# A change to a kernel

A Trainium2 kernel in raw Bass. Each change is traced through the code before it is run; then its result is given, and at the end why.

## The inputs

The reference program's inputs, by name, type and shape:

~~~text
x: float32 [8, 512, 512]
ctx_1024: float32 [8, 120, 512]
g_xattn: float32 [1]
g_ffn: float32 [1]
L0_xattn_Wq: float32 [512, 512]
L0_xattn_bq: float32 [512]
L0_xattn_Wk: float32 [512, 512]
L0_xattn_bk: float32 [512]
L0_xattn_Wv: float32 [512, 512]
L0_xattn_bv: float32 [512]
L0_xattn_We: float32 [8, 512, 512]
L0_xattn_be: float32 [8, 512]
L0_xattn_Wo: float32 [512, 512]
L0_xattn_bo: float32 [512]
L0_ffn_w_gate: float32 [512, 8]
L0_ffn_w_expert: float32 [512, 512]
L0_ffn_b_expert: float32 [512]
~~~

## The kernel

This version passes the check below. Parts that the changes do not touch are left out, as marked.

~~~python
from contextlib import ExitStack
import concourse.bass as bass
from concourse import mybir
F32 = mybir.dt.float32
F32R = mybir.dt.float32r
F16 = mybir.dt.float16
BF16 = mybir.dt.bfloat16
U32 = mybir.dt.uint32
ALU = mybir.AluOpType
ACT = mybir.ActivationFunctionType
AX = mybir.AxisListType
P = 128
B, S, D = 8, 512, 512
SK = 120
H, DK = 16, 32
NE = 8
CAP = 100
NT = S // P
NK = D // P
HJ = P // DK
HALF = B // 2
# ... lines 22 to 27 stand in the diff
SHIFT_UNIT = 1024.0
EPS = 1e-5
NX = 4
STACK = 3 * DK + 1
# ... lines 32 to 35 left out
def build(nc, x, ctx, g_xattn, g_ffn, Wq, bq, Wk, bk, Wv, bv, We, be, Wo, bo, w_gate, w_expert, b_expert, out):
# ... lines 37 to 41 left out
    with ExitStack() as st:
        def sb(name, shape, dt):
            return st.enter_context(nc.sbuf_tensor(name, shape, dt))
        def sem(name):
            return st.enter_context(nc.semaphore(name))
# ... lines 47 to 54 left out
        k_hi = sb("k_hi", [P, B, NK, SK], F16)
        mix_bias = sb("mix_bias", [P, D], F32)
        ident = sb("ident", [P, P], F32)
# ... lines 58 to 64 stand in the diff
        wg = sb("wg", [P, NK, NE], F32)
        wgc = sb("wgc", [P, NK, 2 * NE], F32)
        wog = sb("wog", [P, NK, 2 * NE], F32)
        cb_col = sb("cb_col", [P, 1], F32)
        route_hi = sb("route_hi", [P, 2, NK, DK], F16)
# ... lines 70 to 101 left out
        probs = sb("probs", [SK, 2, HJ, S], F32)
        attn = sb("attn", [P, NK, S], F32)
        rows = sb("rows", [CAP, NE, D], F32)
# ... lines 105 to 112 stand in the diff
            ctxT_lo = pb("ctxT_lo", [P, NK, B * SK], F16)
            k_lo = pb("k_lo", [P, B, NK, SK], F16)
            bv_bc = pb("bv_bc", [SK, D], F32)
        xn = sb("xn", [P, NT, D], F32)
        k_stack = sb("k_stack", [P, 2, HJ, NK * SK], F16)
        xnT_hi = sb("xnT_hi", [P, NK, S], F16)
        xnT_lo = sb("xnT_lo", [P, NK, S], F16)
        q_hi = sb("q_hi", [P, NK, S], F16)
        q_lo = sb("q_lo", [P, NK, S], F16)
        q_stack = sb("q_stack", [P, HJ, NK, S], F16)
        neg_max = sb("neg_max", [P, NT, NK, HJ], F32)
        shift = sb("shift", [H, S], F16)
# ... lines 125 to 147 left out
        ps = st.enter_context(nc.psum_tensor("ps", [P, 8, 512], F32))
        quad = ps[:, 0:4, :]
        num_b, den_b, g0_b, g1_b = (ps[:, i, :] for i in range(4, 8))
        pair_b = (g1_b, g0_b)
# ... lines 152 to 155 left out
        s_setv = sem("s_setv")
        s_tanh = sem("s_tanh")
        s_wt = {n: [sem(f"s_{n}{i}") for i in range(NK)] for n in ("wkT", "wvT", "wqT", "woT")}
# ... lines 159 to 166 left out
        s_bn1 = sem("s_bn1")
        s_mv1 = sem("s_mv1")
# ... lines 169 to 175 stand in the diff
        s_qhi = sem("s_qhi")
        s_qlo = sem("s_qlo")
# ... lines 178 to 181 left out
        s_sh = sem("s_sh")
        s_rq = sem("s_rq")
        s_rsk = sem("s_rsk")
        s_rsh = sem("s_rsh")
        s_sc = sem("s_sc")
        s_ex = sem("s_ex")
        s_val = sem("s_val")
        s_num = sem("s_num")
        s_rec = sem("s_rec")
        s_rhi = sem("s_rhi")
        s_rlo = sem("s_rlo")
# ... lines 193 to 198 left out
        s_x1 = sem("s_x1")
# ... lines 200 to 209 left out
        s_mgh = sem("s_mgh")
        s_mgl = sem("s_mgl")
        s_den = sem("s_den")
        s_gt = sem("s_gt")
        s_px = sem("s_px")
        s_pxe = sem("s_pxe")
# ... lines 216 to 227 left out
        s_tab = sem("s_tab")
# ... lines 229 to 251 left out
        units, made, late = [], {}, []
# ... lines 253 to 275 left out
        def turn(src_of, n, cols, rows):
            def pe(e, b):
                for i in range(n):
                    ins = e.transpose(b[0:rows, i * cols:(i + 1) * cols], src_of(i), ident[0:cols, 0:cols])
                return ins
            return pe
# ... lines 282 to 423 left out
        def first_units_over(e):
            e.wait_ge(s_pa, FIRST_ACT)
            e.wait_ge(s_pv, FIRST_DVE)
            e.wait_ge(s_kst, 16 * 2 * 3 * HJ)
# ... lines 428 to 430 left out
        def ok(b):
            return 0 <= b < B
# ... lines 433 to 441 left out
        def tail_bank_free(e, kind, i):
            n = tail_uses.index((kind, i))
            if n < 2:
                e.wait_ge(s_tab, B - 1 - n)
# ... lines 446 to 450 left out
            elif kind == "mix":
                e.wait_ge(s_x1, 4 * (B - 1) + i + 1)
            else:
                e.wait_ge(s_x2h, i + 1)
                e.wait_ge(s_x2l, i + 1)
# ... lines 456 to 469 stand in the diff
                for i in range(NK):
                    load(slots[slot_of[n]][:, i, :], w[i * P:(i + 1) * P, :], s_wt[n][i])
            load(bias_rows[0:NK, :], bq.rearrange("(t p) -> t p", p=P), s_bqk)
            load(bias_rows[NK:2 * NK, :], bk.rearrange("(t p) -> t p", p=P), s_bqk)
            load(bias_rows[2 * NK:3 * NK, :], bo.rearrange("(t p) -> t p", p=P), s_bqk)
# ... lines 475 to 489 left out
            for ex in range(NE):
# ... lines 491 to 499 left out
                load(slots[slot], w_view(We[ex]), s_raw[slot])
                if ex == 2:
# ... lines 502 to 508 stand in the diff
                    e.wait_ge(s_sc, 4 * max(0, r))
                    load(k_stack[0:3 * DK, slot, :, :], k_scratch[r + 1], s_ks[slot])
                if 1 <= r < B:
                    e.wait_ge(s_x1, 4 * r)
                    load(out_rows[r - 1], xb[:, (r - 1) % NX, :, :], s_st)
# ... lines 514 to 521 left out
                if ok(r + 1):
                    e.wait_ge(s_sc, 4 * (r + 1))
                    e.wait_ge(s_qhi, 4 * (r + 2))
                    for part, src in ((0, q_hi), (2, q_hi), (1, q_lo)):
                        if part == 1:
                            e.wait_ge(s_qlo, 4 * (r + 2))
# ... lines 528 to 536 stand in the diff
            e.wait_ge(s_st, 16 * (B - 1))
            e.wait_ge(s_ls, 16 * NT)
        @block.tensor
        def _(e):
            def mm(out_, a, b, start=True, stop=True, **kw):
                return e.matmul(out_, a, b, start=start, stop=stop, **kw)
            def prepare(_, i):
                u = units[i]
                for s_, n in u["needs"] + u["free"]:
                    e.wait_ge(s_, n)
# ... lines 547 to 550 left out
            def parts3(bank, a_hi, a_lo, b_hi, b_lo, hi_wait=None, lo_wait=None, steps_of=slice(None)):
                steps = [(a_hi(k), b(k), hi_wait, k) for k in range(NK) for b in (b_hi, b_lo)]
                steps += [(a_lo(k), b_hi(k), lo_wait, k) for k in range(NK)]
                for i, (a, b, wait, k) in list(enumerate(steps))[steps_of]:
                    if wait:
# ... lines 556 to 579 stand in the diff
                    e.wait_ge(s_set, SET + 2)
                    e.wait_ge(s_rq, 16 * STACK_DMAS * (b + 1))
                    e.wait_ge(s_rsk, len(ACT_STACKS) * (b + 1))
                    e.wait_ge(s_rsh, 16 * (b + 1))
# ... lines 584 to 590 left out
                ins.then_inc(s_sc, 1)
            def weight_sums(b, g):
                e.wait_ge(s_ex, 4 * b + g + 1)
                if g == 0:
# ... lines 595 to 597 left out
                    e.wait_ge(s_sh, b + 1)
# ... lines 599 to 603 left out
            def value_sums(b, g):
                if g:
                    e.wait_ge(s_num, 4 * b + g)
                for j in range(HJ):
                    row = slice(j * DK, (j + 1) * DK)
                    col = g * P + j * DK
                    ins = mm(num_b[row, :], v_all[:, b, col:col + DK], probs[:, g % 2, j, :])
                ins.then_inc(s_val, 1)
            def values(b, g):
                weight_sums(b, g)
                value_sums(b, g)
# ... lines 615 to 622 stand in the diff
                        for o in range(NK):
                            ins = mm(g0_b[:, k * NE:(k + 1) * NE], w_sum[:, o, k * P:(k + 1) * P],
                                     wog[:, o, NE:2 * NE], start=(o == 0), stop=(o == NK - 1))
                    ins.then_inc(s_mg, 1)
            def x2_turn(b, t):
                e.wait_ge(s_x2n, t + 1)
                tail_bank_free(e, "x2", t)
                for k in range(NK):
                    ins = e.transpose(tail_bank("x2", t)[:, k * P:(k + 1) * P], xn[:, t, k * P:(k + 1) * P],
                                      ident[:, :])
                ins.then_inc(s_x2t, 1)
            def route3(bank, part, hi, lo):
                for i, (w, a) in enumerate(((route_hi, hi), (route_lo, hi), (route_hi, lo))):
                    for k in range(NK):
# ... lines 637 to 649 stand in the diff
                e.wait_ge(s_alo, 4 * b + 4)
                e.wait_ge(s_at, 4 * b + 4)
                route3(num_b, 1, attn_hi, attn_lo).then_inc(s_pat, 1)
            def logits(b, _):
# ... lines 654 to 657 left out
            def q_steps(b, g, steps_of):
                col = slice(g * P, (g + 1) * P)
                return parts3(pair_b[g % 2], lambda k: wqT_hi[:, k, col], lambda k: wqT_lo[:, k, col],
# ... lines 661 to 670 stand in the diff
                q_steps(b, g, slice(0, 6))
            def q_end(b, g):
                q_steps(b, g, slice(6, 3 * NK)).then_inc(s_q, 1)
            def q_tile(b, g):
                q_begin(b, g)
                q_end(b, g)
            def max_scores(b, g):
                e.wait_ge(s_qhi, 4 * b + g + 1)
# ... lines 679 to 687 left out
            def spread_rden(b, g):
                bank = (den_b, num_b)[g % 2]
                e.wait_ge(s_rhi, b + 1)
# ... lines 691 to 698 stand in the diff
            def mix_steps(b, t, steps_of):
                tok = slice(t * P, (t + 1) * P)
# ... lines 701 to 707 stand in the diff
                        e.wait_ge(s_qlo, 4 * (b + 1) + t + 3)
                    else:
# ... lines 710 to 716 stand in the diff
                e.wait_ge(s_mx, 4 * b + 4)
                if ok(b - 1):
                    e.wait_ge(s_at, 4 * (b - 1) + 3)
                else:
                    for s_, n in made[("mix", 1)]:
                        e.wait_ge(s_, n)
# ... lines 723 to 727 left out
            def places(b, _):
                e.wait_ge(s_ch, b + 1)
                e.wait_ge(s_plr, b)
                if b == B - 2:
                    e.wait_ge(s_x1, 4 * (B - 1))
# ... lines 733 to 739 left out
            def table_rows(b, _):
# ... lines 741 to 747 stand in the diff
                    e.wait_ge(s_plr, B - 1)
# ... lines 749 to 751 left out
                ins.then_inc(s_tb, 1)
# ... lines 753 to 773 stand in the diff
                tail_bank_free(e, "row", x_)
                for k in range(NK):
                    ins = e.transpose(tail_bank("row", x_)[:, k * P:k * P + CAP], row_n[:, x_ % 4, k * P:(k + 1) * P],
                                      ident[0:CAP, 0:CAP])
# ... lines 778 to 784 left out
            def row_product(_, x_):
# ... lines 786 to 793 left out
                tok = slice((x_ % 4) * P, (x_ % 4 + 1) * P)
                expert3(quad[:, x_ % 4, :], lambda k: xnT_hi[:, k, tok], lambda k: xnT_lo[:, k, tok]).then_inc(s_tmm, 1)
            def last_product(_, t):
                e.wait_ge(s_x2h, t + 1)
                e.wait_ge(s_x2l, t + 1)
                e.wait_ge(s_to, t + 5)
# ... lines 800 to 806 stand in the diff
                (mix_high, 0, 0), (mix_low, 0, 0), (mix_high, 0, 1), (mix_low, 0, 1), (route_attn, 0, 0),
                (mix_high, 0, 2), (mix_low, 0, 2), (logits, 0, 0), (mix_high, 0, 3), (mix_low, 0, 3),
# ... lines 809 to 814 left out
        def _(e):
            def act(out_, in_, func=ACT.Copy, **kw):
                return e.activation(out_, in_, func, **kw)
            def store_k(half):
                for s_, n in last_k[half]:
                    e.wait_ge(s_, n)
# ... lines 821 to 831 left out
            for i in range(N_FIRST):
                prepare(0, i)
                for half in range(2):
                    if i >= 4 and units[i - 4]["done"] == made[("k", half, NK - 1)]:
                        store_k(half)
            e.wait_ge(s_gates, 16 * 2)
            act(tanh_g[:, :], gates[:, :], ACT.Tanh).then_inc(s_tanh, 1)
# ... lines 839 to 850 stand in the diff
                act(rden_hi[:, :], rden[:, :], scale=hi_sign[:, 0:1]).then_inc(s_rhi, 1)
            def shift_row(b, _):
# ... lines 853 to 858 stand in the diff
                e.wait_ge(s_pat, b)
                act(attn_hi[:, g, :], attn[:, g, :]).then_inc(s_ahi, 1)
            def exp(b, g):
                if b == 0 and g == 0:
                    prologue_over(e)
                e.wait_ge(s_sc, 4 * b + g + 1)
                e.wait_ge(s_val, max(0, 4 * b + g - 1))
                act(probs[:, g % 2, :, :], quad[0:SK, :, :], ACT.Exp,
                    scale=1.0 / (QK_SCALE * QK_SCALE * float(DK) ** 0.5)).then_inc(s_ex, 1)
            def q_high(b, g):
                e.wait_ge(s_q, 4 * b + g + 1)
                e.wait_ge(s_rq, 16 * STACK_DMAS * b)
                e.wait_ge(s_ms, 4 * b)
                act(q_hi[:, g, :], pair_b[g % 2], ACT.Identity, bias=bias_cols[:, g:g + 1]).then_inc(s_qhi, 1)
            def stack_q(b, i):
                part, j = ACT_STACKS[i]
                e.wait_ge(s_qhi, 4 * b + 4)
                e.wait_ge(s_sc, 4 * b)
                act(q_stack[part * DK:(part + 1) * DK, j, :, :],
                    q_hi[j * DK:(j + 1) * DK, :, :]).then_inc(s_rsk, 1)
            def value_out(b, g):
# ... lines 880 to 886 stand in the diff
                act(part_x[:, b % 2, :], g0_b).then_inc(s_pxe, 1)
# ... lines 888 to 890 left out
            def expert_high(b, _):
                if b == B - 1:
                    e.wait_ge(s_we, 16)
                    e.wait_ge(s_q, 4 * B)
                    act(wqT_hi[:, :, :], xb[:, B % NX, :, :], scale=FFN_SCALE).then_inc(s_wehi, 1)
            def gate_mix_high(b, _):
                if b == 0:
                    e.wait_ge(s_mg, 1)
                    act(route_hi[:, 1, :, NE:2 * NE], g0_b[:, 0:NK * NE].rearrange("p (k e) -> p k e", k=NK),
                        scale=mix_scale[:, 0:1]).then_inc(s_mgh, 1)
# ... lines 901 to 907 left out
            def row_high(_, x_):
# ... lines 909 to 911 left out
                elif x_ == 0:
                    e.wait_ge(s_q, 4 * B)
                    e.wait_ge(s_px, B)
                act(xnT_hi[:, :, (x_ % 4) * P:(x_ % 4) * P + CAP],
                    tail_bank("row", x_).rearrange("p (k s) -> p k s", k=NK)[:, :, 0:CAP]).then_inc(s_thi, 1)
            def x2_high(b, t):
# ... lines 918 to 920 left out
                act(q_hi[:, :, t * P:(t + 1) * P],
# ... lines 922 to 938 stand in the diff
                (exp, 0, 3), (value_out, 0, 2), (value_out, 0, 3),
# ... lines 940 to 947 left out
        def _(e):
            e.memset(wgc[:, :, :], 0.0).then_inc(s_setv, 1)
# ... lines 950 to 956 stand in the diff
                                ident[:, g::DK].unsqueeze(2).to_broadcast([P, HJ, DK]),
                                ident[:, NK + g::DK].unsqueeze(2).to_broadcast([P, HJ, DK]),
                                ALU.add).then_inc(s_setv, 1)
            e.tensor_reduce(low_row[:, :], ident[:, :].rearrange("p (m o g) -> p o m g", o=2, g=NK)[:, 1, :, :],
                            AX.XY, ALU.add).then_inc(s_setv, 1)
            e.wait_ge(s_setv, 11)
            e.tensor_scalar(hi_sign[:, :], low_row[:, :], 2.0, -1.0, ALU.mult, ALU.add).then_inc(s_setv, 1)
            e.tensor_reduce(gate_sum[:, :], ident[:, :].rearrange("p (k c) -> p c k", k=NK)[:, 0:2 * NE, :],
                            AX.X, ALU.add).then_inc(s_setv, 1)
            e.wait_ge(s_setv, 13)
            for half, unit_of in enumerate((1.0 / GATE_SCALE, 1.0 / (ATTN_SCALE * MIX_SCALE))):
                cols = slice(half * NE, (half + 1) * NE)
                e.tensor_scalar(gate_sum[:, cols], gate_sum[:, cols], unit_of, None, ALU.mult).then_inc(s_setv, 1)
            for part in (route_hi, route_lo):
                e.memset(part[:, :, :, :], 0.0).then_inc(s_setv, 1)
            e.memset(cb_col[:, :], 0.0).then_inc(s_setv, 1)
            e.memset(wog[:, :, :], 0.0).then_inc(s_setv, 1)
            e.memset(bias_unit[:, 0:2 * NK], QK_SCALE).then_inc(s_setv, 1)
            e.memset(bias_unit[:, 2 * NK:3 * NK], 1.0).then_inc(s_setv, 1)
            e.wait_ge(s_setv, SETV - 2)
            def stats1(b, t):
# ... lines 978 to 981 left out
            def moments1(b, _):
# ... lines 983 to 992 left out
            def normalise1(b, t):
# ... lines 994 to 1002 stand in the diff
                    e.wait_ge(*made["wg_mean"][0])
                    e.tensor_scalar(route_hi[:, 0, :, 0:NE], wgc[:, :, NE:2 * NE], GATE_SCALE, None,
                                    ALU.mult).then_inc(s_route, 1)
                    e.wait_ge(s_route, 1)
                    e.scalar_tensor_tensor(out=route_lo[:, 0, :, 0:NE], in0=wgc[:, :, NE:2 * NE], scalar=GATE_SCALE,
                                           in1=route_hi[:, 0, :, 0:NE], op0=ALU.mult,
                                           op1=ALU.subtract).then_inc(s_route, 1)
                if units[i]["done"] == made[("v", 1)]:
                    for t in range(NT):
                        stats1(0, t)
                    moments1(0, 0)
                if units[i]["done"] == made[("v", 5)]:
# ... lines 1015 to 1020 stand in the diff
                e.wait_ge(*made["mix_bias"][0])
                e.wait_ge(*made["cb"][0])
# ... lines 1023 to 1033 stand in the diff
                e.wait_ge(s_rlo, b)
                e.reciprocal(rden[:, :], den_b).then_inc(s_rec, 1)
            def rden_low(b, _):
# ... lines 1037 to 1043 stand in the diff
            def x1_tile(b, t):
                e.wait_ge(s_mix, 4 * b + t + 1)
                e.wait_ge(s_xbias, b + 1)
                row = xb[:, b % NX, t, :]
                e.scalar_tensor_tensor(out=row, in0=pair_b[t % 2], scalar=1.0 / (ATTN_SCALE * MIX_SCALE), in1=row,
                                       op0=ALU.mult, op1=ALU.add).then_inc(s_x1, 1)
            def stats2(b, t):
                e.wait_ge(s_x1, 4 * b + t + 1)
                e.wait_ge(s_mv2, 4 * b)
                e.bn_stats(bn_raw[:, 1, t, :], xb[:, b % NX, t, :]).then_inc(s_bn2, 1)
            def moments2(b, _):
# ... lines 1055 to 1060 left out
                e.wait_ge(s_bn2, 4 * b + t + 1)
                e.bn_aggr(mv[:, 2 + b % 2, t, :], bn_raw[:, 1, t, :]).then_inc(s_mv2, 1)
# ... lines 1063 to 1069 stand in the diff
                e.wait_ge(s_qhi, 4 * b + g + 1)
                e.scalar_tensor_tensor(out=q_lo[:, g, :], in0=pair_b[g % 2], scalar=bias_cols[:, g:g + 1],
                                       in1=q_hi[:, g, :], op0=ALU.add, op1=ALU.subtract).then_inc(s_qlo, 1)
            def maxima(b, g):
# ... lines 1074 to 1084 left out
            def route_sum(b, _):
                e.wait_ge(s_setv, SETV)
                e.wait_ge(s_pat, b + 1)
                e.wait_ge(s_pxe, b + 1)
# ... lines 1089 to 1091 left out
            def logit_sum(b, _):
# ... lines 1093 to 1097 left out
            def logit_gap(b, _):
# ... lines 1099 to 1103 left out
            def choose(b, _):
# ... lines 1105 to 1118 left out
            def gate_value(b, _):
# ... lines 1120 to 1123 left out
            def gate_mix_low(b, _):
# ... lines 1125 to 1130 left out
            def expert_low(b, _):
# ... lines 1132 to 1135 left out
            def read_places(b, _):
# ... lines 1137 to 1139 left out
                e.tensor_tensor(place_all[:, :, :], pl, choice[:, :, :], ALU.mult).then_inc(s_plr, 1)
                e.wait_ge(s_plr, b + 1)
                link(e.tensor_reduce(place[:, :], place_all[:, :, :], AX.X, ALU.add))
            def enter(b, _):
# ... lines 1144 to 1151 left out
                e.tensor_tensor(entry[:, :, 1, :], choice[:, :, :], wide(gate[:, :]), ALU.mult).then_inc(s_en, 1)
            def add_table(b, _):
                e.wait_ge(s_tb, b + 1)
                e.wait_ge(s_tab, b)
                flat = "p w e -> p (w e)"
                tab = table[:, :, :].rearrange(flat)
# ... lines 1158 to 1180 stand in the diff
                link(e.tensor_scalar(far[:, :], table[:, 0, :], 0.0, FAR, ALU.is_equal, ALU.mult))
                e.scalar_tensor_tensor(out=row_ix[:, :], in0=far[:, :], scalar=-1.0, in1=table[:, 0, :],
                                       op0=ALU.add, op1=ALU.add).then_inc(s_row, 1)
                e.scalar_tensor_tensor(out=row_shift[:, :], in0=table[:, 2, :], scalar=-1.0, in1=table[:, 3, :],
                                       op0=ALU.mult, op1=ALU.mult).then_inc(s_row, 1)
                e.tensor_scalar(coef[:, :], table[:, 1, :], tanh_g[0:CAP, 1:2], 1.0 / FFN_SCALE,
                                ALU.mult, ALU.mult).then_inc(s_row, 1)
                e.tensor_scalar(bias_coef[:, :], table[:, 1, :], tanh_g[0:CAP, 1:2], None, ALU.mult).then_inc(s_row, 1)
            def row_lo(_, x_):
# ... lines 1190 to 1192 left out
                tok = slice((x_ % 4) * P, (x_ % 4) * P + CAP)
                bank = tail_bank("row", x_).rearrange("p (k s) -> p k s", k=NK)[:, :, 0:CAP]
                e.tensor_tensor(xnT_lo[:, :, tok], bank, xnT_hi[:, :, tok],
                                ALU.subtract).then_inc(s_tlo, 1)
# ... lines 1197 to 1213 left out
            def x2_lo(_, t):
                e.wait_ge(s_x2h, t + 1)
                tok = slice(t * P, (t + 1) * P)
                e.tensor_tensor(q_lo[:, :, tok], tail_bank("x2", t).rearrange("p (k s) -> p k s", k=NK),
                                q_hi[:, :, tok], ALU.subtract).then_inc(s_x2l, 1)
            def last_coefs(b, _):
                e.wait_ge(s_gt, b + 1)
                e.scalar_tensor_tensor(out=last_coef[:, :], in0=place[:, :], scalar=CAP + 0.5, in1=gate[:, :],
                                       op0=ALU.is_lt, op1=ALU.mult).then_inc(s_lc, 1)
                e.wait_ge(s_lc, 1)
                e.tensor_scalar(last_gate[:, :], last_coef[:, :], tanh_g[:, 1:2], None, ALU.mult).then_inc(s_lc, 1)
                e.wait_ge(s_lc, 2)
                e.tensor_scalar(last_coef[:, :], last_gate[:, :], 1.0 / FFN_SCALE, None, ALU.mult).then_inc(s_lc, 1)
            def last_bias(b, t):
# ... lines 1228 to 1231 left out
                e.scalar_tensor_tensor(out=row, in0=b_bc[:, :], scalar=last_gate[:, t:t + 1], in1=row,
                                       op0=ALU.mult, op1=ALU.add).then_inc(s_lb, 1)
            def last_out(b, t):
                e.wait_ge(s_lm, t + 1)
                e.wait_ge(s_lb, t + 1)
                e.wait_ge(s_lc, 3)
                row = xb[:, b % NX, t, :]
# ... lines 1239 to 1245 stand in the diff
                (last_attn_low, 0, 0), (last_attn_low, 0, 1), (divide, 0, 2), (divide, 0, 3), (row_bias, 0, 0),
                (row_out, 0, 0), (last_attn_low, 0, 2), (last_attn_low, 0, 3), (row_lo, 0, 2), (row_bias, 0, 1),
                (row_out, 0, 1), (row_lo, 0, 3), (row_bias, 0, 2),
                (x1_tile, 0, 0), (stats2, 0, 0), (moment2, 0, 0), (row_bias, 0, 3),
# ... lines 1250 to 1261 left out
        def _(e):
# ... lines 1263 to 1291 left out
            def rstd1(b, _):
# ... lines 1293 to 1299 left out
            def rstd2(b, _):
# ... lines 1301 to 1330 left out
            def attn_low(b, g):
# ... lines 1332 to 1334 left out
                e.tensor_tensor(attn_lo[:, g, :], attn[:, g, :], attn_hi[:, g, :],
                                ALU.subtract).then_inc(s_alo, 1)
            def add_bias(b, _):
                e.wait_ge(s_setv, SETV)
                e.wait_ge(s_xn, 4 * b + 4)
# ... lines 1340 to 1343 left out
            def clear_rows(b, _):
                prologue_over(e)
# ... lines 1346 to 1352 stand in the diff
            run([B - 2], [(rstd2, -1, 0), (add_bias, 0, 0), (add_bias, 1, 0)] + attn_lows)
            run([B - 1], [(rstd2, -1, 0)])
# ... lines 1355 to 1357 left out
            def gather(x_):
                e.indirect_dma_start(
                    out=rows[:, x_, :], out_offset=None, in_=out_flat[0:(B - 1) * S, :],
                    in_offset=bass.IndirectOffsetOnAxis(ap=row_ix[:, x_:x_ + 1], axis=0),
                    bounds_check=(B - 1) * S - 1, oob_is_err=False).then_inc(s_ga[x_], 16)
# ... lines 1363 to 1392 left out
~~~

## The check

Each version is built for the chip and then run in the instruction-level simulator with its race detector on. The run must end, and the outputs must be finite and agree with the reference within bounds. A version can fail by a data race, a semaphore race, a deadlock, NaN or inf, wrong values, a read of memory that it has not written, or a refusal by the build. The simulator fills memory that was never written with NaN and refuses most reads of bytes that still belong to an earlier tile. The race detector takes semaphore waits and drains, with what follows from them, as order. Queue order serves between TensorE's matmuls and transposes, except in the row-tile case below; on another engine it does not order a compute instruction's write after an earlier compute instruction's read, whatever the distance. It also counts as data races, when nothing orders them, two engines on one PSUM bank and 32-partition quadrant, reads included; two matmuls from different row tiles of one tiling mode into one bank and quadrant; and two Pool instructions in which different Q7 cores both read or both write the same 16 partitions, the cores being counted from each operand's start partition. A wait on an engine's compute instruction covers its earlier compute instructions. Most reads of SBUF or PSUM bytes last written under another tensor's name are refused, padding included.

## Change 1, to the kernel above

~~~diff
--- before.py
+++ after.py
@@ -22,6 +22,7 @@
 QK_SCALE = 16.0
 V_SCALE = 16.0
 ATTN_SCALE = 4.0
+RDEN_SCALE = 64.0
 MIX_SCALE = 64.0
 FFN_SCALE = 64.0
 GATE_SCALE = 64.0
@@ -58,7 +59,7 @@
         tri = sb("tri", [P, P], BF16)
         ones_bf = sb("ones_bf", [P, P], BF16)
         den_sel = sb("den_sel", [SK, NK, DK], F32)
-        head_sel = sb("head_sel", [P, NK, P], F32R)
+        head_sel = sb("head_sel", [P, NK, P], F16)
         gate_sum = sb("gate_sum", [P, 2 * NE], F32)
         low_row = sb("low_row", [P, 1], F32)
         hi_sign = sb("hi_sign", [P, 1], F32)
@@ -105,8 +106,10 @@
         attn_hi = sb("attn_hi", [P, NK, S], F16)
         attn_lo = sb("attn_lo", [P, NK, S], F16)
         rden = sb("rden", [P, S], F32)
-        rden_hi = sb("rden_hi", [P, S], F32R)
-        rden_both = sb("rden_both", [P, S], F32R)
+        rden_hi = sb("rden_hi", [P, S], F16)
+        rden_both = sb("rden_both", [P, S], F16)
+        xn_hi = sb("xn_hi", [P, NK, NT, P], F16)
+        xn_lo = sb("xn_lo", [P, NK, NT, P], F16)
         with ExitStack() as pro:
             ctx_raw = pb("ctx_raw", [SK, B, D], F32)
             ctxT_hi = pb("ctxT_hi", [P, NK, B * SK], F16)
@@ -169,7 +172,8 @@
         s_ve1 = sem("s_ve1")
         s_rs1 = sem("s_rs1")
         s_xn = sem("s_xn")
-        s_xt = sem("s_xt")
+        s_xth = sem("s_xth")
+        s_xtl = sem("s_xtl")
         s_xhi = sem("s_xhi")
         s_xlo = sem("s_xlo")
         s_q = sem("s_q")
@@ -456,14 +460,15 @@
         def places_bank(b):
             return g1_b if b == B - 2 else den_b
         def table_bank(b):
-            return g0_b if b == B - 3 else g1_b if b == B - 2 else num_b
-        def x_bank(t):
-            return pair_b[(0, 0, 1, 0)[t]]
+            return g0_b if b == B - 3 else g1_b
         block = st.enter_context(nc.Block())
         @block.sync
         def _(e):
             def load(dst, src, s):
                 e.dma_start(dst, src).then_inc(s, 16)
+            def turn(dst, src, s):
+                e.dma_start(dst.rearrange("p k (t s) -> p (k t) s", t=NT), src.rearrange("p k t s -> p (k t s)"),
+                            transpose=True).then_inc(s, 16)
             def w_view(w):
                 return w.rearrange("(t p) d -> p t d", p=P)
             def load_tiles(n, w):
@@ -502,7 +507,15 @@
                     load(xb[:, 1, :, :], x_rows[1], s_x[1])
             e.wait_ge(s_ws, 5)
             load(xb[:, 2, :, :], x_rows[2], s_x[2])
+            def turn_x(b):
+                e.wait_ge(s_q, 4 * b)
+                e.wait_ge(s_px, b)
+                e.wait_ge(s_xhi, 4 * (b + 1))
+                turn(xnT_hi, xn_hi, s_xth)
+                e.wait_ge(s_xlo, 4 * (b + 1))
+                turn(xnT_lo, xn_lo, s_xtl)
             first_units_over(e)
+            turn_x(0)
             for r in range(-1, B):
                 if ok(r + 1):
                     slot = (r + 1) % 2
@@ -528,9 +541,8 @@
                         for j in range(HJ):
                             if (part, j) not in ACT_STACKS:
                                 load(q_stack[part * DK:(part + 1) * DK, j, :, :], src[j * DK:(j + 1) * DK, :, :], s_rq)
-                    e.wait_ge(s_sh, r + 2)
-                    load(q_stack[3 * DK:STACK, :, :, :].rearrange("o j g s -> o (j g) s"),
-                         shift[:, :], s_rsh)
+                if ok(r + 2):
+                    turn_x(r + 2)
             for t in range(NT):
                 e.wait_ge(s_lo, t + 1)
                 load(out_rows[B - 1][:, t, :], xb[:, (B - 1) % NX, t, :], s_ls)
@@ -556,24 +568,6 @@
                         e.wait_ge(wait[0], wait[1] + k + 1)
                     ins = mm(bank, a, b, start=(i == 0), stop=(i == len(steps) - 1))
                 return ins
-            def x_turn(b, t):
-                if b == 0 and t == 0:
-                    first_units_over(e)
-                e.wait_ge(s_xn, 4 * b + t + 1)
-                if t in (0, 2):
-                    if ok(b - 2):
-                        e.wait_ge(s_x1, 4 * (b - 2) + 3 + t // 2)
-                    elif ok(b - 1):
-                        e.wait_ge(s_qhi, 4 * b)
-                        e.wait_ge(s_qlo, 4 * b)
-                        for s_, n in made[("mix", NK - 1)]:
-                            e.wait_ge(s_, n)
-                if t % 2:
-                    e.wait_ge(s_xhi, 4 * b + (t + 1) // 2)
-                    e.wait_ge(s_xlo, 4 * b + (t + 1) // 2)
-                for k in range(NK):
-                    ins = e.transpose(x_bank(t)[:, k * P:(k + 1) * P], xn[:, t, k * P:(k + 1) * P], ident[:, :])
-                ins.then_inc(s_xt, 1)
             def scores(b, g):
                 if g == 0:
                     e.wait_ge(s_setv, SETV)
@@ -615,8 +609,7 @@
             def gate_mix(b, _):
                 if b == 0:
                     e.wait_ge(s_ws, NE - 1)
-                    e.wait_ge(s_xhi, 4 * 1 + 3)
-                    e.wait_ge(s_xlo, 4 * 1 + 3)
+                    e.wait_ge(s_pxe, 2)
                     for s_, n in made["wog"]:
                         e.wait_ge(s_, n)
                     for k in range(NK):
@@ -637,13 +630,15 @@
                         ins = mm(bank[k * DK:(k + 1) * DK, :], w[:, part, k, :], a[:, k, :], start=(i == 0), stop=(i == 2))
                 return ins
             def route_x(b, _):
-                e.wait_ge(s_xhi, 4 * b + 4)
-                e.wait_ge(s_xlo, 4 * b + 4)
+                e.wait_ge(s_xth, 16 * (b + 1))
+                e.wait_ge(s_xtl, 16 * (b + 1))
+                if ok(b - 2):
+                    e.wait_ge(s_x1, 4 * (b - 1))
                 if b == 0:
                     e.wait_ge(s_route, 2)
                 elif b == 1:
-                    e.wait_ge(s_mgh, 1)
-                    e.wait_ge(s_mgl, 1)
+                    e.wait_ge(s_qhi, 4)
+                    e.wait_ge(s_qlo, 4)
                 route3(g0_b, 0, xnT_hi, xnT_lo).then_inc(s_px, 1)
             def route_attn(b, _):
                 e.wait_ge(s_ahi, 4 * b + 4)
@@ -661,10 +656,19 @@
                               lambda k: xnT_hi[:, k, :], lambda k: xnT_lo[:, k, :], steps_of=steps_of)
             def q_begin(b, g):
                 if g == 0:
-                    e.wait_ge(s_xhi, 4 * b + 4)
-                    e.wait_ge(s_xlo, 4 * b + 4)
+                    if b == 0:
+                        first_units_over(e)
+                    e.wait_ge(s_xth, 16 * (b + 1))
+                    e.wait_ge(s_xtl, 16 * (b + 1))
+                    if ok(b - 2):
+                        e.wait_ge(s_x1, 4 * (b - 1) - 1)
+                    if ok(b - 3):
+                        e.wait_ge(s_tab, b - 2)
                 elif g == 1:
                     e.wait_ge(s_pxe, b + 1)
+                    if b == 1:
+                        e.wait_ge(s_mgh, 1)
+                        e.wait_ge(s_mgl, 1)
                 else:
                     e.wait_ge(s_qhi, 4 * b + g - 1)
                     e.wait_ge(s_qlo, 4 * b + g - 1)
@@ -691,8 +695,6 @@
                 e.wait_ge(s_rlo, b + 1)
                 if g < 2:
                     e.wait_ge(s_num, 4 * b + 4)
-                    if ok(b - 2) and b < B - 1:
-                        e.wait_ge(s_tab, b - 1)
                 else:
                     e.wait_ge(s_at, 4 * b + g - 1)
                 mm(bank, head_sel[:, g, :], rden_both[:, :]).then_inc(s_bc, 1)
@@ -701,7 +703,7 @@
                 return parts3(pair_b[t % 2], lambda k: attn_hi[:, k, tok], lambda k: attn_lo[:, k, tok],
                               lambda k: mixT_hi[:, k, :], lambda k: mixT_lo[:, k, :],
                               (s_ahi, 4 * b), (s_alo, 4 * b), steps_of)
-            def mix_high(b, t):
+            def mix_begin(b, t):
                 if t < 2:
                     if ok(b + 1):
                         e.wait_ge(s_qhi, 4 * (b + 1) + t + 3)
@@ -710,7 +712,12 @@
                         tail_bank_free(e, "mix", t)
                 else:
                     e.wait_ge(s_x1, 4 * b + t - 1)
-                mix_steps(b, t, slice(0, 2 * NK))
+                mix_steps(b, t, slice(0, NK))
+            def mix_middle(b, t):
+                mix_steps(b, t, slice(NK, 2 * NK))
+            def mix_high(b, t):
+                mix_begin(b, t)
+                mix_middle(b, t)
             def mix_low(b, t):
                 mix_steps(b, t, slice(2 * NK, 3 * NK)).then_inc(s_mix, 1)
             def max_turn(b, _):
@@ -741,7 +748,7 @@
                 e.wait_ge(s_en, b + 1)
                 e.wait_ge(s_tab, b)
                 if b < B - 3:
-                    e.wait_ge(s_num, 4 * (b + 2) + 4)
+                    e.wait_ge(s_x1, 4 * (b + 1) + 3)
                 elif b == B - 3:
                     e.wait_ge(s_x1, 4 * (B - 1))
                 else:
@@ -753,21 +760,20 @@
             def late_unit(i):
                 return prepare, 1, N_FIRST + i
             run([-1], [
-                (x_turn, 1, 0), late_unit(0), (x_turn, 1, 1), (x_turn, 1, 2), (x_turn, 1, 3), late_unit(1),
-                (q_tile, 1, 0), (route_x, 1, 0), (max_scores, 1, 0), (q_tile, 1, 1), (q_tile, 1, 2), (max_scores, 1, 1),
+                late_unit(0), late_unit(1), (q_tile, 1, 0), (route_x, 1, 0), (max_scores, 1, 0), (q_tile, 1, 1), (q_tile, 1, 2), (max_scores, 1, 1),
                 (q_tile, 1, 3), (max_scores, 1, 2), late_unit(2), (max_scores, 1, 3), late_unit(3), (max_turn, 1, 0),
-                late_unit(4), (x_turn, 2, 0), (scores, 1, 0),
+                late_unit(4), (scores, 1, 0),
             ])
             run(range(0, B - 1), [
-                (x_turn, 1, 1), (x_turn, 1, 2), (scores, 0, 1), (values, 0, 0), (x_turn, 1, 3),
-                (scores, 0, 2), (values, 0, 1), (gate_mix, 0, 0), (scores, 0, 3), (route_x, 1, 0), (q_tile, 1, 0),
+                (logits, -1, 0), (route_x, 1, 0), (scores, 0, 1), (values, 0, 0), (table_rows, -2, 0),
+                (scores, 0, 2), (values, 0, 1), (gate_mix, 0, 0), (scores, 0, 3), (q_tile, 1, 0),
                 (values, 0, 2), (max_scores, 1, 0), (values, 0, 3),
-                (q_tile, 1, 1), (table_rows, -2, 0), (q_tile, 1, 2), (max_scores, 1, 1),
+                (q_tile, 1, 1), (q_tile, 1, 2), (max_scores, 1, 1),
                 (spread_rden, 0, 0), (spread_rden, 0, 1), (q_begin, 1, 3), (spread_rden, 0, 2), (spread_rden, 0, 3),
                 (q_end, 1, 3),
                 (mix_high, 0, 0), (max_scores, 1, 2), (mix_low, 0, 0), (places, -1, 0), (mix_high, 0, 1),
-                (max_scores, 1, 3), (mix_low, 0, 1), (route_attn, 0, 0), (mix_high, 0, 2), (max_turn, 1, 0),
-                (mix_low, 0, 2), (logits, 0, 0), (mix_high, 0, 3), (x_turn, 2, 0), (scores, 1, 0), (mix_low, 0, 3),
+                (max_scores, 1, 3), (mix_low, 0, 1), (route_attn, 0, 0), (mix_begin, 0, 2), (max_turn, 1, 0),
+                (mix_middle, 0, 2), (mix_low, 0, 2), (mix_high, 0, 3), (scores, 1, 0), (mix_low, 0, 3),
             ])
             def row_turn(_, x_):
                 e.wait_ge(s_txn, x_ + 1)
@@ -800,7 +806,8 @@
                 tok = slice(t * P, (t + 1) * P)
                 expert3(quad[:, t, :], lambda k: q_hi[:, k, tok], lambda k: q_lo[:, k, tok]).then_inc(s_lm, 1)
             run([B - 1], [
-                (scores, 0, 1), (values, 0, 0), (scores, 0, 2), (table_rows, -2, 0), (values, 0, 1), (places, -1, 0),
+                (logits, -1, 0), (scores, 0, 1), (values, 0, 0), (table_rows, -2, 0), (scores, 0, 2), (values, 0, 1),
+                (places, -1, 0),
                 (scores, 0, 3), (weight_sums, 0, 2), (table_rows, -1, 0), (value_sums, 0, 2), (values, 0, 3),
                 (row_turn, 0, 0), (spread_rden, 0, 0), (spread_rden, 0, 1), (row_turn, 0, 1), (row_product, 0, 0),
                 (spread_rden, 0, 2), (spread_rden, 0, 3), (row_turn, 0, 2), (row_product, 0, 1), (row_turn, 0, 3),
@@ -839,12 +846,13 @@
             e.wait_ge(s_tanh, 1)
             act(mix_scale[:, :], tanh_g[:, 0:1], scale=MIX_SCALE / NE).then_inc(s_tanh, 1)
             e.wait_ge(s_tanh, 2)
+            def x_hi(b, t):
+                e.wait_ge(s_xn, 4 * b + t + 1)
+                e.wait_ge(s_xth, 16 * b)
+                act(xn_hi[:, :, t, :], xn[:, t, :].rearrange("p (k s) -> p k s", k=NK)).then_inc(s_xhi, 1)
+            for t in range(NT):
+                x_hi(0, t)
             first_units_over(e)
-            def x_hi(b, t):
-                e.wait_ge(s_xt, 4 * b + t + 1)
-                e.wait_ge(s_q, 4 * b)
-                e.wait_ge(s_px, b)
-                act(xnT_hi[:, :, t * P:(t + 1) * P], x_bank(t).rearrange("p (k s) -> p k s", k=NK)).then_inc(s_xhi, 1)
             def rden_high(b, _):
                 e.wait_ge(s_rec, b + 1)
                 e.wait_ge(s_bc, 4 * b)
@@ -853,6 +861,10 @@
                 e.wait_ge(s_mt, b + 1)
                 e.wait_ge(s_rsh, 16 * b)
                 act(shift[:, :], den_b[0:H, :], scale=1.0 / SHIFT_UNIT).then_inc(s_sh, 1)
+                e.wait_ge(s_sc, 4 * b)
+                e.wait_ge(s_sh, b + 1)
+                e.dma_start(q_stack[3 * DK:STACK, :, :, :].rearrange("o j g s -> o (j g) s"),
+                            shift[:, :]).then_inc(s_rsh, 16)
             def attn_high(b, g):
                 e.wait_ge(s_at, 4 * b + g + 1)
                 e.wait_ge(s_mix, 4 * b)
@@ -880,7 +892,7 @@
                 e.wait_ge(s_val, 4 * b + g + 1)
                 e.wait_ge(s_ahi, 4 * b)
                 e.wait_ge(s_alo, 4 * b)
-                act(attn[:, g, :], num_b).then_inc(s_num, 1)
+                act(attn[:, g, :], num_b, scale=1.0 / RDEN_SCALE).then_inc(s_num, 1)
             def route_x_out(b, _):
                 e.wait_ge(s_px, b + 1)
                 e.wait_ge(s_pte, max(0, b - 1))
@@ -922,17 +934,17 @@
                     tail_bank("x2", t).rearrange("p (k s) -> p k s", k=NK)).then_inc(s_x2h, 1)
             late_unit = lambda i: (prepare, 1, N_FIRST + i)
             run([-1], [
-                (x_hi, 1, 0), (x_hi, 1, 1), (x_hi, 1, 2), (x_hi, 1, 3), late_unit(1), (q_high, 1, 0),
-                (route_x_out, 1, 0), (q_high, 1, 1), (q_high, 1, 2), (q_high, 1, 3), (stack_q, 1, 0), (stack_q, 1, 1),
-                late_unit(2), late_unit(3), (shift_row, 1, 0), late_unit(4), (x_hi, 2, 0), (exp, 1, 0),
+                late_unit(1), (q_high, 1, 0), (route_x_out, 1, 0), (q_high, 1, 1), (x_hi, 2, 0), (x_hi, 2, 1),
+                (q_high, 1, 2), (x_hi, 2, 2), (x_hi, 2, 3), (q_high, 1, 3), (stack_q, 1, 0), (stack_q, 1, 1),
+                late_unit(2), late_unit(3), (shift_row, 1, 0), late_unit(4), (exp, 1, 0),
             ])
             run(range(0, B - 1), [
-                (x_hi, 1, 1), (x_hi, 1, 2), (exp, 0, 1), (value_out, 0, 0), (x_hi, 1, 3),
-                (exp, 0, 2), (value_out, 0, 1), (gate_mix_high, 0, 0), (exp, 0, 3), (route_x_out, 1, 0), (q_high, 1, 0),
+                (route_x_out, 1, 0), (exp, 0, 1), (value_out, 0, 0), (exp, 0, 2), (x_hi, 2, 0), (value_out, 0, 1),
+                (gate_mix_high, 0, 0), (x_hi, 2, 1), (exp, 0, 3), (q_high, 1, 0), (x_hi, 2, 2), (x_hi, 2, 3),
                 (value_out, 0, 2), (value_out, 0, 3), (gate_exp, -1, 0),
                 (q_high, 1, 1), (rden_high, 0, 0), (q_high, 1, 2), (attn_high, 0, 0), (attn_high, 0, 1),
                 (attn_high, 0, 2), (attn_high, 0, 3), (q_high, 1, 3),
-                (stack_q, 1, 0), (stack_q, 1, 1), (expert_high, 1, 0), (shift_row, 1, 0), (x_hi, 2, 0), (exp, 1, 0),
+                (stack_q, 1, 0), (stack_q, 1, 1), (expert_high, 1, 0), (shift_row, 1, 0), (exp, 1, 0),
             ])
             run([B - 1], [
                 (exp, 0, 1), (value_out, 0, 0), (gate_exp, -1, 0), (exp, 0, 2), (value_out, 0, 1),
@@ -950,7 +962,7 @@
             e.memset(den_sel[:, :, :], 0.0).then_inc(s_setv, 1)
             e.wait_ge(s_setv, 2)
             for g in range(NK):
-                e.memset(den_sel[:, g, g::NK], 1.0 / ATTN_SCALE).then_inc(s_setv, 1)
+                e.memset(den_sel[:, g, g::NK], 1.0 / (ATTN_SCALE * RDEN_SCALE)).then_inc(s_setv, 1)
             e.wait_ge(s_set, 2)
             for g in range(NK):
                 e.tensor_tensor(head_sel[:, g, :].rearrange("p (j d) -> p j d", d=DK),
@@ -994,9 +1006,14 @@
                 e.wait_ge(s_rs1, b + 1)
                 e.wait_ge(s_mv1, 4 * b + 4)
                 if ok(b - 1):
-                    e.wait_ge(s_xt, 4 * (b - 1) + t + 1)
+                    e.wait_ge(s_xlo, 4 * (b - 1) + t + 1)
                 e.tensor_scalar(xn[:, t, :], xb[:, b % NX, t, :], mv[:, b % 2, t, 0:1], rstd[:, b % 2, t:t + 1],
                                 ALU.subtract, ALU.mult).then_inc(s_xn, 1)
+            def x_lo(b, t):
+                e.wait_ge(s_xhi, 4 * b + t + 1)
+                e.wait_ge(s_xtl, 16 * b)
+                e.tensor_tensor(xn_lo[:, :, t, :], xn[:, t, :].rearrange("p (k s) -> p k s", k=NK),
+                                xn_hi[:, :, t, :], ALU.subtract).then_inc(s_xlo, 1)
             for i in range(N_FIRST):
                 prepare(0, i)
                 if units[i]["done"] == made["wg_mean"]:
@@ -1015,6 +1032,8 @@
                     e.wait_ge(s_pt, CTX_TURNED)
                     for t in range(NT):
                         normalise1(0, t)
+                    for t in range(NT):
+                        x_lo(0, t)
             first_units_over(e)
             def scale_bias(_, __):
                 e.wait_ge(s_tanh, 2)
@@ -1023,11 +1042,6 @@
                 e.tensor_scalar(mix_bias[:, :], mix_bias[:, :], tanh_g[:, 0:1], None, ALU.mult).then_inc(s_setv, 1)
                 e.tensor_scalar(cb_col[0:2 * NE, :], cb_col[0:2 * NE, :], tanh_g[0:2 * NE, 0:1], ATTN_SCALE * MIX_SCALE,
                                 ALU.mult, ALU.mult).then_inc(s_setv, 1)
-            def x_lo(b, t):
-                e.wait_ge(s_xhi, 4 * b + t + 1)
-                tok = slice(t * P, (t + 1) * P)
-                e.tensor_tensor(xnT_lo[:, :, tok], x_bank(t).rearrange("p (k s) -> p k s", k=NK),
-                                xnT_hi[:, :, tok], ALU.subtract).then_inc(s_xlo, 1)
             def reciprocal(b, _):
                 e.wait_ge(s_den, b + 1)
                 e.wait_ge(s_rhi, b)
@@ -1037,7 +1051,7 @@
                 e.wait_ge(s_rhi, b + 1)
                 e.wait_ge(s_rec, b + 1)
                 e.scalar_tensor_tensor(out=rden_both[:, :], in0=rden[:, :], scalar=low_row[:, 0:1],
-                                       in1=rden_hi[:, :].bitcast(F32), op0=ALU.mult, op1=ALU.subtract).then_inc(s_rlo, 1)
+                                       in1=rden_hi[:, :], op0=ALU.mult, op1=ALU.subtract).then_inc(s_rlo, 1)
             def divide(b, g):
                 e.wait_ge(s_bc, 4 * b + g + 1)
                 e.tensor_tensor(attn[:, g, :], (den_b, num_b)[g % 2], attn[:, g, :], ALU.mult).then_inc(s_at, 1)
@@ -1063,7 +1077,7 @@
             def normalise2(b, t):
                 e.wait_ge(s_rs2, b + 1 + t // 2)
                 e.wait_ge(s_mv2, 4 * b + t + 1)
-                e.wait_ge(s_xt, 4 * b + t + 1)
+                e.wait_ge(s_xlo, 4 * b + t + 1)
                 e.tensor_scalar(xn[:, t, :], xb[:, b % NX, t, :], mv[:, 2 + b % 2, t, 0:1],
                                 rstd[:, 2 + b % 2, t:t + 1], ALU.subtract, ALU.mult).then_inc(s_x2n, 1)
             def q_low(b, g):
@@ -1158,23 +1172,25 @@
                 e.tensor_tensor(tab, table_bank(b)[0:CAP, 0:NW * NE], tab, ALU.add).then_inc(s_tab, 1)
             late_unit = lambda i: (prepare, 1, N_FIRST + i)
             run([-1], [
-                (x_lo, 1, 0), late_unit(0), (x_lo, 1, 1), (x_lo, 1, 2), (x_lo, 1, 3), late_unit(1), (scale_bias, 1, 0),
-                (q_low, 1, 0), (maxima, 1, 0), (q_low, 1, 1), (stats1, 2, 0), (stats1, 2, 1), (q_low, 1, 2),
-                (maxima, 1, 1), (q_low, 1, 3), (maxima, 1, 2), late_unit(2), (maxima, 1, 3),
-                (stats1, 2, 2), (stats1, 2, 3), (moments1, 2, 0), late_unit(3), (normalise1, 2, 0), late_unit(4),
-                (normalise1, 2, 1), (normalise1, 2, 2), (x_lo, 2, 0), (normalise1, 2, 3),
+                late_unit(0), late_unit(1), (scale_bias, 1, 0),
+                (stats1, 2, 0), (stats1, 2, 1), (stats1, 2, 2), (stats1, 2, 3), (moments1, 2, 0),
+                (q_low, 1, 0), (maxima, 1, 0), (normalise1, 2, 0), (normalise1, 2, 1), (normalise1, 2, 2),
+                (normalise1, 2, 3), (q_low, 1, 1), (q_low, 1, 2), (maxima, 1, 1), (x_lo, 2, 0), (x_lo, 2, 1),
+                (q_low, 1, 3), (maxima, 1, 2), late_unit(2), (maxima, 1, 3), (x_lo, 2, 2), (x_lo, 2, 3),
+                late_unit(3), late_unit(4),
             ])
             run(range(0, B - 1), [
-                (x_lo, 1, 1), (x_lo, 1, 2), (stats2, -1, 2), (stats2, -1, 3), (moments2, -1, 0), (enter, -2, 0),
-                (x_lo, 1, 3), (gate_mix_low, 0, 0), (stats1, 2, 0), (stats1, 2, 1), (stats1, 2, 2), (stats1, 2, 3),
-                (moments1, 2, 0), (logit_gap, -1, 0), (choose, -1, 0), (q_low, 1, 0), (maxima, 1, 0),
-                (reciprocal, 0, 0), (q_low, 1, 1), (add_table, -2, 0), (rden_low, 0, 0),
+                (logit_sum, -1, 0), (stats1, 2, 0), (stats1, 2, 1), (stats1, 2, 2), (stats1, 2, 3), (moments1, 2, 0),
+                (stats2, -1, 2), (stats2, -1, 3), (moments2, -1, 0),
+                (normalise1, 2, 0), (normalise1, 2, 1), (normalise1, 2, 2), (normalise1, 2, 3), (gate_mix_low, 0, 0),
+                (logit_gap, -1, 0), (choose, -1, 0), (add_table, -2, 0),
+                (x_lo, 2, 0), (x_lo, 2, 1), (q_low, 1, 0), (x_lo, 2, 2), (maxima, 1, 0),
+                (reciprocal, 0, 0), (x_lo, 2, 3), (rden_low, 0, 0), (q_low, 1, 1),
                 (divide, 0, 0), (divide, 0, 1), (q_low, 1, 2), (divide, 0, 2), (divide, 0, 3), (maxima, 1, 1),
                 (q_low, 1, 3),
                 (maxima, 1, 2), (x1_tile, 0, 0), (read_places, -1, 0), (maxima, 1, 3), (x1_tile, 0, 1),
-                (route_sum, 0, 0), (stats2, 0, 0), (stats2, 0, 1), (x1_tile, 0, 2), (normalise1, 2, 0),
-                (logit_sum, 0, 0), (normalise1, 2, 1), (normalise1, 2, 2), (x_lo, 2, 0), (gate_value, -1, 0),
-                (expert_low, 1, 0), (x1_tile, 0, 3), (normalise1, 2, 3),
+                (route_sum, 0, 0), (stats2, 0, 0), (stats2, 0, 1), (x1_tile, 0, 2),
+                (gate_value, -1, 0), (enter, -1, 0), (expert_low, 1, 0), (x1_tile, 0, 3),
             ])
             def row_index(_, __):
                 e.wait_ge(s_tab, B - 1)
@@ -1239,7 +1255,7 @@
                 e.scalar_tensor_tensor(out=row, in0=quad[:, t, :], scalar=last_coef[:, t:t + 1], in1=row,
                                        op0=ALU.mult, op1=ALU.add).then_inc(s_lo, 1)
             run([B - 1], [
-                (stats2, -1, 2), (stats2, -1, 3), (moments2, -1, 0), (enter, -2, 0), (logit_gap, -1, 0),
+                (logit_sum, -1, 0), (stats2, -1, 2), (stats2, -1, 3), (moments2, -1, 0), (logit_gap, -1, 0),
                 (choose, -1, 0), (gate_value, -1, 0), (add_table, -2, 0), (read_places, -1, 0),
                 (enter, -1, 0), (add_table, -1, 0), (row_index, 0, 0),
                 (reciprocal, 0, 0), (rden_low, 0, 0), (row_lo, 0, 0), (divide, 0, 0), (divide, 0, 1), (row_lo, 0, 1),
@@ -1346,7 +1362,7 @@
                 e.wait_ge(s_mg, 1)
                 e.memset(rows[:, :, :], 0.0).then_inc(s_clr, 1)
             attn_lows = [(attn_low, 0, g) for g in range(NK)]
-            batch = [(rstd2, -1, 0), (rstd1, 2, 0), (add_bias, 0, 0)] + attn_lows
+            batch = [(rstd1, 2, 0), (rstd2, -1, 0), (add_bias, 0, 0)] + attn_lows
             run(range(-1, 2), batch)
             clear_rows(0, 0)
             run(range(2, B - 2), batch)
~~~

### Trace

1. Hunks in order.
- Constant `RDEN_SCALE`. `head_sel`, `rden_hi` and `rden_both` go to F16. New `xn_hi`, `xn_lo`.
- `s_xt` is split into `s_xth` and `s_xtl`.
- `table_bank` uses g1_b instead of num_b; `x_bank` is removed.
- SP gains `turn` and `turn_x` (DMA transposes) and loses the `shift` load.
- PE loses `x_turn`. Waits change in `gate_mix`, `route_x`, `q_begin`, `spread_rden` and `table_rows`; `mix_high` is split.
- ACT: `x_hi` writes `xn_hi`, `shift_row` issues the DMA, `value_out` is scaled.
- DVE: `den_sel` values, `x_lo`, `xn` guards.
- The run lists are reordered, the Pool batch included.

2. Space: `xn_hi` and `xn_lo` are 4*4*128*2 = 4096 bytes each, so +8192. `head_sel` saves 1024 and the two rden tensors 2048. Growth is 5120 bytes; the total cannot be formed from the printed lines.

3. Is the transpose legal and right? Source F16 `[128, 2048]`, destination SBUF `[128, 16, 128]`, issued on SP. The Trainium skill (DMA page) allows 2-byte dtypes from HWDGE into SBUF. Block k*4+t of the source is `xn_hi[:, k, t, :]`, holding token s by feature p. It lands at `xnT_hi[p, k, t*128+s]`, the layout that `q_steps` reads. Both transposes are on SP, one stream, so the page's corruption hazard between two streams does not arise.

4. Can increments of `s_xth` mix? `turn_x(b)` waits `s_q >= 4*b`, and the q tiles of b-1 waited `s_xth >= 16*b`. So transpose b-1 is complete before b starts. For b=0 no wait is needed; b=1 needs s_q 4; b=7 needs 28. `xnT` readers are covered by `s_q` and `s_px`. `x_hi(b)` waits `s_xth 16*b` and `x_lo(b)` waits `s_xtl 16*b` before rewriting their sources. Closed.

5. `xn` reuse: `normalise1` and `normalise2` now wait `s_xlo` for their t. `x_lo` waited `s_xhi`, so both readers are done.

6. `shift_row`: waits `s_rsh 16*b`, writes `shift`, waits `s_sc 4*b` (q_stack free) and `s_sh b+1`, then issues the DMA. PE waits `s_rsh 16*(b+1)`. The source is complete and the destination is free.

7. Numbers: den is scaled by 1/(4*64), so rden is 256/den. num is scaled by 1/64, giving 4*num/den as before. 256 fits F16. The residual after `rden_hi` is at most about 256*2^-11, and hi plus lo keep about 22 bits. `head_sel` is 0/1. No wrong value is seen.

8. `table_rows` in g1_b, b=0 in round 2: it waits `s_x1 >= 4*1+3`, so `x1_tile(1,2)` has read g1_b. The next writer is `q_begin(3,0)`, which waits `s_tab >= 1`. For b=B-4 the q of B-1 waits `s_tab >= B-3`. Ordered. The `s_tab` wait dropped in `spread_rden` protected num_b, no longer a table bank.

9. Does x_lo(0,t) inside DVE's first-unit loop deadlock? It waits `s_xhi`, which ACT sets only after all N_FIRST units and tanh. If PE needs DVE evacuations later than ("v",5) for ACT's remaining units, the engines would wait in a ring. The unit list is left out. The `store_k` condition puts the k units at least four before the end, and v5 appears late, so few units may remain. Open, not shown.

10. The round order otherwise: `turn_x(r+2)` in SP's round r waits for q and route of r+1 and `x_hi`/`x_lo` of r+2, all issued in round r on PE, ACT and DVE. `route_x(r+2)` comes first in round r+1. No cycle is visible. The bank used by `logits`, and its waits, are left out.

11. Waits lost with `x_turn`. For b=1, t in (0,2), the old code had:
`e.wait_ge(s_qhi, 4 * b)`, `e.wait_ge(s_qlo, 4 * b)` and `for s_, n in made[("mix", NK - 1)]: e.wait_ge(s_, n)`.
The first two reappear in `route_x` under `elif b == 1`. The third reappears nowhere. Does another line order the last late unit's evacuation before the next writes of g0_b and g1_b?

12. Round -1 on PE ends `(max_turn, 1, 0), late_unit(4), (scores, 1, 0)`. Round 0 starts with `route_x(1)` into g0_b; later comes `q_tile(1, 0)` into g1_b. `route_x(1)` waits `s_xth 32`, `s_xtl 32`, `s_qhi 4` and `s_qlo 4`. On DVE, `x_lo(1,3)` and `q_low(0,3)` stand before `late_unit(3), late_unit(4)`; on ACT, `x_hi(1,3)` stands before `late_unit(4)`. So these waits cover neither engine's evacuation of late unit 4, nor DVE's of unit 3. `scores(0,0)` waits `s_rsh`, issued from `shift_row(0)` on ACT, also before late unit 4.

13. By `q_tile(1,0)`, PE has waited for `s_ex 2` and more, which are ACT instructions after late unit 4, so ACT's read is covered. For DVE: `gate_mix` waits `s_pxe 2` (ACT) and `made["wog"]`; `s_mgl` is waited only in `q_begin` g == 1. ACT's `x_hi(2,0)` depends on DVE's `normalise1(2)`, but it follows exp(0,2), so scores(0,3) does not carry it. No printed wait covers DVE's late unit 4 before `q_tile(1,0)`.

14. The banks of the late units are in left-out lines. The removed wait guarded x_turn's writes of g1_b and g0_b, which points to a late unit there, or to num_b being covered through PE order. PE writing a bank that DVE still reads is the PSUM collision of the Trainium skill's PSUM page, and a race here.

15. Weighing: transposes, semaphores, scales and table banks close. The likeliest fault is the lost wait on `made[("mix", NK - 1)]`, which leaves PE's batch 1 writes unordered with DVE's read of the last mix unit. The step 9 ring is possible but rests on unseen lines. The forecast is a data race.

Verdict before the run: it fails with a data race (chance of passing: 42 in 100).

### Result

The version passed the check. It also gave the right result on a Trainium2 chip.

## Why change 1 passed

A near version deadlocked:

~~~text
DeadlockException: Deadlock detected!
simulate(): machine quiescent with 22 timeline(s) still parked — deadlock:
  Core 0: ACT waits for DVE, DVE waits for ACT.
  Core 0: ACT is stuck at I-4445 (EventSemaphore, just before kernel.py:824): s_xn (Sem148) is 8 and must be >= 9. DVE I-5482 (TensorScalarPtr, kernel.py:1010) would add 1, but comes 2 instructions after I-5478, where DVE is stuck; 23 more instructions would add to it.
  Core 0: DVE is stuck at I-5478 (TensorScalarPtr, kernel.py:1141): s_mgh (Sem189) is 0 and must be >= 1. ACT I-4452 (Activation, kernel.py:824) would add 1, but comes 4 instructions after I-4445, where ACT is stuck.
[cut]
~~~

From that version to this one:

~~~diff
--- before.py
+++ after.py
@@ -1182,6 +1182,6 @@
             run(range(0, B - 1), [
                 (logit_sum, -1, 0), (stats1, 2, 0), (stats1, 2, 1), (stats1, 2, 2), (stats1, 2, 3), (moments1, 2, 0),
-                (stats2, -1, 2), (stats2, -1, 3), (moments2, -1, 0), (gate_mix_low, 0, 0),
-                (normalise1, 2, 0), (normalise1, 2, 1), (normalise1, 2, 2), (normalise1, 2, 3),
+                (stats2, -1, 2), (stats2, -1, 3), (moments2, -1, 0),
+                (normalise1, 2, 0), (normalise1, 2, 1), (normalise1, 2, 2), (normalise1, 2, 3), (gate_mix_low, 0, 0),
                 (logit_gap, -1, 0), (choose, -1, 0), (add_table, -2, 0),
                 (x_lo, 2, 0), (x_lo, 2, 1), (q_low, 1, 0), (x_lo, 2, 2), (maxima, 1, 0),
~~~

The code's rule is that each engine serves its list in order, so a wait hangs if the increment it needs stands behind an instruction blocked on that wait. The place that the message shows is round 0. ACT runs `(exp, 0, 2), (x_hi, 2, 0), (value_out, 0, 1), (gate_mix_high, 0, 0)`, and `x_hi(2, 0)` waits `s_xn` >= 4*2+0+1 = 9.

The near version put `(gate_mix_low, 0, 0)` before the four `normalise1` entries on DVE. Its message shows the ring. ACT is stuck with `s_xn` at 8 of the 9 it needs, while the DVE instruction that would raise it, I-5482, stands behind I-5478. I-5478 waits `s_mgh` >= 1, which ACT I-4452 would raise, behind the stuck I-4445.

In the passing version, `(normalise1, 2, 3), (gate_mix_low, 0, 0)` brings `s_xn` to 12 first. `x_hi(2, 0)` passes, `gate_mix_high` raises `s_mgh`, and `gate_mix_low` passes. The printed guard of `normalise1` does not lead back: `s_xlo` needs `x_lo(1, t)`, served in round -1, and the Pool batch now serves `(rstd1, 2, 0)` first.

The simulator passed this version, and the result states a correct run on a Trainium2 chip. The near version on a chip: not run.

The trace in hindsight. Step 10 says "No cycle is visible" without setting ACT's list beside DVE's. It never tested `gate_mix_low` against `x_hi(2, 0)`, the pair whose order decides the case. Both lists are printed. The same step's "`route_x(r+2)` comes first in round r+1" is not exact: PE's list has `(logits, -1, 0)` before it, which counts from round 1 on.

Steps 12 to 15 followed a lost wait to a race. Step 13's "No printed wait covers DVE's late unit 4 before `q_tile(1,0)`" overlooked `prologue_over(e)` in `exp` at b=0, g=0. Its body is left out, but by its name it likely waits for the late units. `weight_sums(0, 0)` then waits `s_ex` >= 1 on PE before `q_tile(1, 0)`. That likely covers `g1_b`. For `route_x(1)`, which comes earlier and writes `g0_b`, the late units' banks are not printed, so only the run's clean result speaks. The race detector reported none, so the passing version does not have the fault as the checker counts it. Step 9's ring also did not occur.

Step 7's bound of 256*2^-11 assumes den at least 1, which it did not state.

To carry over. When a change reorders the per-engine run lists, pair each wait with the entry that increments it and check, in the engines' lists, that the incrementing entry does not stand behind an instruction blocked, directly or through other entries, on the waiting one. Before calling a removed wait lost, follow helper calls such as `prologue_over(e)` on other engines whose semaphores the writer already waits for.
